# A change to a kernel

A Trainium2 kernel in raw Bass. Each change is traced through the code before it is run; then its result is given, and at the end why.

## The inputs

The reference program's inputs, by name, type and shape:

~~~text
x: float32 [4, 2048, 512]
ctx_1024: float32 [4, 154, 512]
g_xattn: float32 [1]
g_ffn: float32 [1]
L0_xattn_Wq: float32 [512, 512]
L0_xattn_Wk: float32 [512, 512]
L0_xattn_Wv: float32 [512, 512]
L0_xattn_Wo: float32 [512, 512]
L0_ffn_W_r: float32 [512, 512]
L0_ffn_W_k: float32 [512, 512]
L0_ffn_W_v: float32 [512, 512]
L0_ffn_mu_r: float32 [512]
L0_ffn_mu_k: float32 [512]
~~~

## The kernel

This version passes the check below. Parts that the changes do not touch are left out, as marked.

~~~python
from contextlib import ExitStack
import concourse.bass as bass
from concourse import mybir
F32 = mybir.dt.float32
F32R = mybir.dt.float32r
F16 = mybir.dt.float16
ALU = mybir.AluOpType
ACT = mybir.ActivationFunctionType
AX = mybir.AxisListType
HI, LO = 0, 1
PRODUCTS = ((HI, HI), (HI, LO), (LO, HI))
def flamingo_block(nc, x, ctx_columns, g_xattn, g_ffn, Wq, Wk, Wv, Wo, W_r, W_k, W_v, mu_r, mu_k, out):
    B, T, D = x.shape
    H = 16
    DH = D // H
    P = 128
    C = D // P
    G = H // 4
    N = 512
    TT = N // P
    BLOCKS = B * T // N
# ... lines 22 to 26 left out
    EPS = 1e-5
# ... lines 28 to 34 left out
    with ExitStack() as ctx:
        def sb(name, shape, dt):
            return ctx.enter_context(nc.sbuf_tensor(name, shape, dt))
        def psum(name):
            return ctx.enter_context(nc.psum_tensor(name, [P, 512], F32))
        def sem(name):
            return ctx.enter_context(nc.semaphore(name))
        def as_loaded(name):
            with nc.sbuf_tensor(f"{name}_loaded", [P, 2, C, N], F32) as whole:
                return whole[:, LO, :, :]
        def parts(name):
            return as_loaded(name), sb(name, [P, 2, C, N], F32R)
        (WqT_loaded, WqT), (WoT_loaded, WoT), (WrT_loaded, WrT), (WkT2_loaded, WkT2), (WvT2_loaded, WvT2) = (
            parts(n) for n in ("WqT", "WoT", "WrT", "WkT2", "WvT2"))
# ... lines 49 to 51 left out
        with nc.sbuf_tensor("x2_before", [P, C * N], F32), nc.sbuf_tensor("x2", [P, C, N + 1], F32) as x2:
            pass
        buf2 = sb("buf2", [P, 2, C, N], F32R)
        sb("x2_end", [P, 2 * C], F32)
        buf3_loaded, buf3 = parts("buf3")
        buf4 = sb("buf4", [P, 2, C, N], F32R)
        k_all = sb("k_all", [P, G, S], F32R)
        k_low = sb("k_low", [P, G, P], F32R)
        k_tail = sb("k_tail", [P, 2, G, 4, TAIL], F32R)
        v_main = sb("v_main", [P, 2, D], F16)
        v_tail = sb("v_tail", [P, 2, G, 4, TAIL], F16)
        ones_main = sb("ones_main", [P, DH], F16)
        ones_tail = sb("ones_tail", [P, 4, DH], F16)
        xa = sb("xa", [P, TT, D], F32)
        x1 = sb("x1", [P, TT, D], F32)
        pq = sb("pq", [P, 5, 2, N], F16)
        place = sb("place", [P, 8, N], F32)
        mm = sb("mm", [P, TT, P], F32)
        mT = sb("mT", [P, N], F32R)
        tail_rows = sb("tail_rows", [P, B], F32)
        ident = sb("ident", [P, P], F32)
        negsel = sb("negsel", [P, G, P], F32R)
        mask = sb("mask", [P, 1], F32)
        minus_half = sb("minus_half", [P, 1], F32)
        flag = sb("flag", [P, BLOCKS], F32)
        carry = sb("carry", [P, C], F32)
        mu = sb("mu", [P, 2, C], F32)
# ... lines 79 to 84 stand in the diff
        nm = sb("nm", [P, 2, TT], F32)
        nb = sb("nb", [P, 2, TT], F32)
        eps = sb("eps", [P, 1], F32)
        recip = sb("recip", [P, N // 32], F32)
        k2 = (place[:, 0, :], place[:, 1, :])
        th = (place[:, 4, :], place[:, 2, :])
        kept = place[:, 3, :]
        attn32 = place[:, 5, :]
        diff = place[:, 4:8, :]
        xn2 = (xa[:, 0, :], xa[:, 1, :])
        q32 = (xa[:, 2, :], xa[:, 3, :], xa[:, 2, :], xa[:, 3, :])
        xk_end, xr_end = xnT, buf4
        k2_end = [place[:, c % 2, N // 2 * (c // 2):N // 2 * (c // 2 + 1)] for c in range(C)]
        th_end = [buf3_loaded[:, t, :] for t in range(TT)]
        s_bank = [psum(f"s_bank{n}") for n in range(4)]
        o_bank, d_bank = psum("o_bank"), psum("d_bank")
        g_bank = [psum(f"g_bank{n}") for n in range(2)]
        ident_ready, heads_ready, tails_ready, mask_ready, consts_ready = (
# ... lines 103 to 122 left out
        x1_loaded = [sem(f"x1_loaded{t}") for t in range(TT)]
        out_stored = [sem(f"out_stored{t}") for t in range(TT)]
        bn_ready, mean_ready, var_eps_ready, rstd_ready, norm_ready = (
            [sem(f"{n}{which}") for which in (1, 2)]
            for n in ("bn_ready", "mean_ready", "var_eps_ready", "rstd_ready", "norm_ready"))
        dve_small = sem("dve_small")
        xn1_ready = sem("xn1_ready")
        xn2_ready = sem("xn2_ready")
        xT_done, xT_hi, xT_lo = sem("xT_done"), sem("xT_hi"), sem("xT_lo")
        q_done, q_hi, q_copied, q_lo = sem("q_done"), sem("q_hi"), sem("q_copied"), sem("q_lo")
        max_done = sem("max_done")
        reduced = sem("reduced")
        mT_done, mT_ready = sem("mT_done"), sem("mT_ready")
        scores_done = sem("scores_done")
        p_hi, p_full, p_lo = sem("p_hi"), sem("p_full"), sem("p_lo")
        av_done = sem("av_done")
        d_turned, recip_ready, recip_spread, attn32_ready = (
            sem(n) for n in ("d_turned", "recip_ready", "recip_spread", "attn32_ready"))
        attn_hi, attn_lo = sem("attn_hi"), sem("attn_lo")
        wo_done, x1_ready = sem("wo_done"), sem("x1_ready")
        x2_done, x2_ready = sem("x2_done"), sem("x2_ready")
# ... lines 144 to 149 stand in the diff
        xk_lo, xr_lo = sem("xk_lo"), sem("xr_lo")
        k_done, k2_ready, k2_hi, k2_lo = (sem(n) for n in ("k_done", "k2_ready", "k2_hi", "k2_lo"))
        relu_ready = [sem("relu01_ready"), sem("relu23_ready")]
        out_last = sem("out_last")
        r_done, th_ready, v_done, u_ready, out_ready = (sem(n) for n in ("r_done", "th_ready", "v_done", "u_ready", "out_ready"))
        SCORE_UNITS = G * 5
        score_bank = [s_bank[n % 4] for _ in range(G) for n in range(5)]
        ROUNDS = [[(g, t) for t in range(3)] for g in range(3)] + [[(g, 3) for g in range(3)], [(3, t) for t in range(3)], [(3, 3)]]
        MAX_UNITS = 4 * len(ROUNDS)
        LAST = BLOCKS - 1
        xT_bank = [d_bank, s_bank[1], s_bank[2], s_bank[3]]
        x2_bank = [(o_bank, d_bank)[t % 2] for t in range(TT)]
        mT_bank = o_bank
        xk_bank = [(o_bank, d_bank)[c % 2] for c in range(C)]
        xr_bank = [d_bank, d_bank, o_bank, d_bank]
        K_BANK = R_BANK = V_BANK = WO_BANK = [g_bank[n] for n in (0, 1, 0, 1)]
        HALF = N // 2
        K_END = s_bank[0:2] + s_bank[3:4] + g_bank[0:1]
        R_END = [g_bank[1], d_bank, g_bank[1], d_bank]
        V_END = [s_bank[2], o_bank, s_bank[0], s_bank[1]]
# ... lines 170 to 175 stand in the diff
        late = ((Wo, WoT, WoT_loaded), (W_k, WkT2, WkT2_loaded), (W_v, WvT2, WvT2_loaded), (W_r, WrT, WrT_loaded))
        weights = early + late
        gate_of = {len(early): gate[:, 2:3], len(early) + 2: gate[:, 3:4]}
        EARLY_UNITS, ALL_UNITS = C * len(early), C * len(weights)
        def units(n):
            return range(C * n, C * n + C)
        ctx_loaded_at, ctx_parts = (buf3_loaded, xnT_loaded), (buf3, xnT)
        TILES, FIRST_TILE = (2, 3), (0, 2)
        KV = [(0, "k", g) for g in range(G)] + [(0, "v", m) for m in range(2)] + [
            (1, "k", 0), (1, "k", 1), (1, "v", 0), (1, "k", 2), (1, "v", 1), (1, "k", 3), (1, "v", 2)]
        KV_UNITS, FIRST_LATER = len(KV), G + 2
        LATER_STORES = [16 * (B - 1) if kind == "k" else 16 for _, kind, _ in KV[G + 2:]]
        kv_bank = s_bank[0:3] + s_bank[0:1] + [o_bank, d_bank] + [g_bank[n % 2] for n in range(7)]
        k_stage = place[:, 0:3, :].rearrange("p a n -> p (a n)").bitcast(F32R).rearrange("p (h s n) -> p h s n", h=2, s=2)
        first_keys = x1[:, :, :].bitcast(F32R).rearrange("p a n -> p (a n)").rearrange("p (s g n) -> p s g n", s=2, g=G)
        def v_stage(m):
            return place[:, (4, 7, 6)[m], :].bitcast(F16).rearrange("p (s n) -> p s n", s=2)
# ... lines 193 to 204 left out
        def half(h):
            return slice(HALF * h, HALF * h + HALF)
        def halves(h):
            return LAST * C + C * h
# ... lines 209 to 214 left out
        def _(sp):
            def load_weight(u, signal):
                sp.dma_start(w_loaded(u), weights[u // C][0][P * (u % C):P * (u % C) + P, :]).then_inc(signal, 16)
            def load_ctx(item):
                first, last = P * FIRST_TILE[item], P * (FIRST_TILE[item] + TILES[item])
                sp.dma_start(ctx_loaded_at[item][:, :, 0:last - first],
                             ctx_columns[:, first:last].rearrange("(c p) n -> p c n", p=P)).then_inc(ctx_loaded[item], 16)
# ... lines 222 to 252 left out
            def load_x1(i, t):
                sp.dma_start(x1[:, t, :], x_tiles[i, t]).then_inc(x1_loaded[t], 16)
# ... lines 255 to 270 left out
            def store_out(i, t):
                sp.wait_ge(out_ready, i * TT + t + 1)
                sp.dma_start(out_tiles[i, t], x1[:, t, :] if t < TT - 1 else kept).then_inc(out_stored[t], 16)
            def keep_x1(i):
                later(sp, out_stored[TT - 1], 16 * i)
                sp.wait_ge(xn2_last, i + 1)
                sp.dma_start(kept, x1[:, TT - 1, :]).then_inc(x1_kept, 16)
# ... lines 278 to 299 left out
            def step(i, ffn, pre):
                if pre:
# ... lines 302 to 328 left out
                if pre:
# ... lines 330 to 334 left out
                if pre:
# ... lines 336 to 340 left out
            with sp.Fori(1, BLOCKS - 1) as i:
                step(i, True, True)
            step(BLOCKS - 1, True, False)
            for t in range(TT - 1):
                store_out(BLOCKS - 1, t)
            sp.wait_ge(out_last, 1)
            sp.dma_start(out_tiles[BLOCKS - 1, TT - 1], kept).then_inc(out_stored[TT - 1], 16)
            for t in range(TT):
                sp.wait_ge(out_stored[t], 16 * BLOCKS)
        @block.gpsimd
        def _(pool):
# ... lines 352 to 366 left out
            link(nc.gpsimd.memset(ones_tail[:, :, :], 1.0))
            link(nc.gpsimd.affine_select(out=ones_tail[:, :, :], in_=ones_tail[:, :, :], compare_op=ALU.is_ge, fill=0.0,
                                         base=-OVER, pattern=[[-DH, 4], [0, DH]], channel_multiplier=1))
            link(nc.gpsimd.affine_select(out=ones_tail[:, :, :], in_=ones_tail[:, :, :], compare_op=ALU.is_ge, fill=0.0,
                                         base=DH - 1, pattern=[[DH, 4], [0, DH]], channel_multiplier=-1))
            link(nc.gpsimd.memset(tail_rows[:, :], 1.0))
            link(nc.gpsimd.affine_select(out=tail_rows[:, :], in_=tail_rows[:, :], compare_op=ALU.is_ge, fill=0.0,
                                         base=-OVER, pattern=[[-DH, B]], channel_multiplier=1))
            nc.gpsimd.affine_select(out=tail_rows[:, :], in_=tail_rows[:, :], compare_op=ALU.is_ge, fill=0.0,
                                    base=DH - 1, pattern=[[DH, B]], channel_multiplier=-1).then_inc(tails_ready, 1)
            pool.wait_ge(heads_ready, 1)
            link(nc.gpsimd.memset(eps[:, :], EPS))
            pool.wait_ge(ident_ready, 1)
            link(nc.gpsimd.memset(flag[:, 0:BLOCKS:PER_BATCH], 0.0))
            link(nc.gpsimd.memset(carry[:, :], 0.0))
            link(nc.gpsimd.memset(mm[:, :, :], 0.0))
            link(nc.gpsimd.memset(k_tail[:].bitcast(F32), 0.0))
            nc.gpsimd.memset(v_tail[:, :, :, :, :], 0.0).then_inc(consts_ready, 1)
# ... lines 385 to 392 stand in the diff
                    return
                pool.wait_ge(rstd_ready[which], n)
                nc.gpsimd.tensor_tensor(nb[:, which, t:t + 1], nm[:, which, t:t + 1], rstd[:, which, t:t + 1], ALU.mult).then_inc(norm_ready[which], 1)
            def first_column(i):
                later(pool, r_done, i * TT)
                later(pool, carry_ready, i)
                nc.gpsimd.tensor_tensor(x2[:, :, 0], carry[:, :], flag[:, bass.ds(i, 1)].to_broadcast([P, C]), ALU.mult).then_inc(x2_first, 1)
            def difference(i, t):
                pool.wait_ge(x2_ready, i * TT + t + 1)
                if t == 0:
                    pool.wait_ge(x2_first, i + 1)
                    pool.wait_ge(attn_hi, (i + 1) * G)
                tokens, before = slice(1 + P * t, 1 + P * t + P), slice(P * t, P * t + P)
                nc.gpsimd.tensor_tensor(diff[:, :, before], x2[:, :, tokens], x2[:, :, before], ALU.subtract).then_inc(diff_ready, 1)
            def q_low(i, g):
                pool.wait_ge(q_copied, i * G + g + 1)
                nc.gpsimd.tensor_tensor(buf4[:, LO, g, :], q32[g], buf4[:, HI, g, :].bitcast(F32), ALU.subtract).then_inc(q_lo, 1)
            def k2_square(i, c):
                wait_relu(pool, i, c)
                nc.gpsimd.tensor_tensor(k2[c % 2], k2[c % 2], k2[c % 2], ALU.mult).then_inc(k2_ready, 1)
# ... lines 413 to 415 left out
            def attn_low(i, g):
                pool.wait_ge(attn_hi, i * G + g + 1)
                nc.gpsimd.tensor_tensor(buf3[:, LO, g, :], attn32, buf3[:, HI, g, :].bitcast(F32), ALU.subtract).then_inc(attn_lo, 1)
            def output(i, t):
# ... lines 420 to 422 left out
                rows = x1[:, t, :] if t < TT - 1 else kept
                nc.gpsimd.tensor_tensor(rows, th[t % 2], rows, ALU.add).then_inc(out_ready, 1)
# ... lines 425 to 461 left out
            def step(i, ffn, pre):
                if ffn:
                    k2_parts(i - 1)
                if pre:
                    norm(0, i + 1, 0)
                    norm(0, i + 1, 1)
                for g in range(1, G):
# ... lines 469 to 471 left out
                    if pre:
# ... lines 473 to 475 left out
                if pre:
# ... lines 477 to 483 left out
                if not pre:
# ... lines 485 to 497 left out
            with pool.Fori(1, BLOCKS - 1) as i:
                step(i, True, True)
            step(BLOCKS - 1, True, False)
            output(LAST - 1, TT - 1)
            norm(1, LAST, 0)
            norm(1, LAST, 1)
            difference(LAST, 0)
            norm(1, LAST, 2)
            difference(LAST, 2)
            norm(1, LAST, 3)
            difference(LAST, 3)
            for h in range(2):
                for c in range(C):
                    n = halves(h) + c + 1
                    pool.wait_ge(relu_ready[0], 2 * LAST + C * h + c + 1)
                    nc.gpsimd.tensor_tensor(k2_end[c], k2_end[c], k2_end[c], ALU.mult).then_inc(k2_ready, 1)
                    pool.wait_ge(k2_hi, n)
                    nc.gpsimd.tensor_tensor(buf1[:, LO, c, half(h)], k2_end[c], buf1[:, HI, c, half(h)].bitcast(F32),
                                            ALU.subtract).then_inc(k2_lo, 1)
            for t in range(TT - 1):
                pool.wait_ge(u_ready, LAST * TT + t + 2)
                nc.gpsimd.tensor_tensor(x1[:, t, :], th_end[t], x1[:, t, :], ALU.add).then_inc(out_ready, 1)
        @block.scalar
        def _(act):
# ... lines 522 to 563 left out
            def norm2(i, t, pre):
                if t >= 2:
                    act.wait_ge(x2_done, i * TT + t - 1)
                elif pre:
                    act.wait_ge(xT_done, (i + 1) * TT + t + 1)
                act.wait_ge(norm_ready[1], i * (TT - 1) + t + 1)
                nc.scalar.activation(xn2[t % 2], x1[:, t, :], ACT.Identity, bias=nb[:, 1, t:t + 1],
# ... lines 571 to 611 left out
            def attn_high(i, g):
                act.wait_ge(attn32_ready, i * G + g + 1)
                high(buf3[:, HI, g, :], attn32, attn_hi)
# ... lines 615 to 628 left out
            def xk_high(i, c):
                mix_high(i, buf3, c, xk_bank, xk_mixed, xk_hi)
# ... lines 631 to 656 left out
            def step(i, ffn, pre):
# ... lines 658 to 682 left out
                for g in range(1, G):
# ... lines 684 to 688 left out
                    if pre and g == 3:
# ... lines 690 to 699 left out
                    if pre:
                        for t in ((0, 1), (2, 3), ())[g - 1]:
                            norm1(i + 1, t)
                if pre:
# ... lines 704 to 706 left out
                if not pre:
# ... lines 708 to 713 left out
                for t in range(TT):
                    if t < TT - 1:
                        norm2(i, t, pre)
                    x2_copy(i, t)
                if pre:
# ... lines 719 to 722 left out
            with act.Fori(1, BLOCKS - 1) as i:
                step(i, True, True)
            step(BLOCKS - 1, True, False)
            def end_high(dst, h, c, mixed_ready, hi_ready):
                act.wait_ge(mixed_ready, halves(h) + c + 1)
                high(dst[:, HI, c, half(h)], MIX_END[c % 2][:, half(h)], hi_ready)
# ... lines 729 to 732 left out
            def end_relu(h, c):
# ... lines 734 to 736 left out
                nc.scalar.activation(k2_end[c], K_END[c][:, half(h)], ACT.Relu).then_inc(relu_ready[0], 1)
            def end_k2_high(h, c):
                act.wait_ge(k2_ready, halves(h) + c + 1)
                high(buf1[:, HI, c, half(h)], k2_end[c], k2_hi)
            def end_tanh(t):
                act.wait_ge(r_done, LAST * TT + t + 1)
                nc.scalar.activation(th_end[t], R_END[t][:, :], ACT.Tanh, scale=0.5).then_inc(th_ready, 1)
            def end_x2_copy(t):
                act.wait_ge(x2_done, LAST * TT + t + 1)
                later(act, r_done, LAST * TT)
                nc.scalar.activation(x2[:, :, 1 + P * t:1 + P * t + P],
                                     X2_END[t][:, :].rearrange("p (c n) -> p c n", c=C), ACT.Copy).then_inc(x2_ready, 1)
            norm2(LAST, 0, False)
            norm2(LAST, 1, False)
# ... lines 751 to 753 left out
            norm2(LAST, 2, False)
# ... lines 755 to 777 left out
        def _(dve):
# ... lines 779 to 782 left out
            def weight_low(units):
                for u in units:
                    dve.wait_ge(w_hi, u + 1)
                    if u // C in gate_of:
                        nc.vector.scalar_tensor_tensor(w_part(u, LO), w_loaded(u), gate_of[u // C], w_part(u, HI).bitcast(F32),
                                                       ALU.mult, ALU.subtract).then_inc(w_lo, 1)
# ... lines 789 to 795 left out
            def kv_low_part(u):
                dve.wait_ge(kv_hi, u + 1)
                if KV[u] == (0, "v", 0):
                    nc.vector.scalar_tensor_tensor(kv_place(u, LO), kv_product(u), mask[:, :], kv_place(u, HI),
                                                   ALU.mult, ALU.subtract).then_inc(kv_lo, 1)
# ... lines 801 to 804 left out
            def moments(which, i, t, src):
                nc.vector.bn_stats(stats[:, which, t, :], src).then_inc(bn_ready[which], 1)
                dve.wait_ge(bn_ready[which], i * TT + t + 1)
                nc.vector.tensor_scalar(nm[:, which, t:t + 1], stats[:, which, t, 1:2], stats[:, which, t, 4:5], -0.5,
                                        ALU.add, ALU.mult).then_inc(mean_ready[which], 1)
                nc.vector.bn_aggr(mv[:, which, t, :], stats[:, which, t, :]).then_inc(mean_ready[which], 1)
# ... lines 811 to 827 left out
            def xT_low(i, t):
                dve.wait_ge(xT_hi, i * TT + t + 1)
                cols = slice(P * t, P * t + P)
                src = xT_bank[t][:, :].rearrange("p (c n) -> p c n", c=C)
                nc.vector.tensor_tensor(xnT[:, LO, :, cols], src, xnT[:, HI, :, cols].bitcast(F32), ALU.subtract).then_inc(xT_lo, 1)
            def reduce_max(i, r, heads=range(4)):
                (g, t), pairs = ROUNDS[r][0], len(ROUNDS[r])
                for j in heads:
                    if r == j == 0:
                        later(dve, mT_done, i)
                    dve.wait_ge(max_done, i * MAX_UNITS + 4 * r + j + 1)
                    scores = s_bank[j][:, 0:S * pairs].rearrange("p (n s) -> p n s", n=pairs)
                    column = TAIL * j + g
                    maxima = mm[:, t:t + pairs, column] if ROUNDS[r][-1][1] > t else mm[:, t, column:column + pairs]
                    nc.vector.reduce_max(maxima, scores, AX.X).then_inc(reduced, 1)
# ... lines 843 to 845 left out
            def attend(i, g):
# ... lines 847 to 855 left out
                dve.wait_ge(recip_ready, n)
                nc.vector.transpose(attn32, recip[:, :, None].to_broadcast([P, N // 32, 32])).then_inc(recip_spread, 1)
                dve.wait_ge(recip_spread, n)
                nc.vector.tensor_tensor(attn32, o_bank[:, :], attn32, ALU.mult).then_inc(attn32_ready, 1)
            def k_relu(i, c, bank=K_BANK):
                dve.wait_ge(k_done, i * C + c + 1)
                dve.wait_ge(k2_lo, i * C + c - 1)
                nc.vector.tensor_scalar(k2[c % 2], bank[c][:, :], 0.0, None, ALU.max).then_inc(relu_ready[1], 1)
            def gated(i, t, bank):
                dve.wait_ge(th_ready, i * TT + t + 1)
                dve.wait_ge(v_done, i * TT + t + 1)
                nc.vector.scalar_tensor_tensor(th[t % 2], th[t % 2], 1.0, bank[:, :], ALU.add, ALU.mult).then_inc(u_ready, 1)
            def residual(i, t, whole=True):
                dve.wait_ge(x1_loaded[t], 16 * (i + 1))
                dve.wait_ge(wo_done, i * TT + t + 1)
                nc.vector.tensor_tensor(x1[:, t, :], WO_BANK[t][:, :], x1[:, t, :], ALU.add).then_inc(x1_ready, 1)
                if whole:
                    moments2(i, t)
# ... lines 874 to 879 stand in the diff
                dve.wait_ge(x2_done, i * TT + t - 1)
                nc.vector.tensor_scalar(xn2[t % 2], x1[:, t, :], mv[:, 1, t, 0:1], rstd[:, 1, t:t + 1],
                                        ALU.subtract, ALU.mult).then_inc(xn2_last, 1)
            def difference_last(i, half):
                if half == 0:
                    dve.wait_ge(diff_ready, (i + 1) * (TT - 1))
                    dve.wait_ge(x2_half, i + 1)
                else:
                    dve.wait_ge(x2_ready, (i + 1) * TT)
                chunks = slice(2 * half, 2 * half + 2)
                nc.vector.tensor_tensor(diff[:, chunks, N - P:N], x2[:, chunks, N - P + 1:N + 1], x2[:, chunks, N - P:N],
                                        ALU.subtract).then_inc(diff_last[half], 1)
            def keep_carry(i):
                dve.wait_ge(x2_ready, (i + 1) * TT)
                dve.wait_ge(x2_first, i + 1)
                nc.vector.tensor_copy(carry[:, :], x2[:, :, N]).then_inc(carry_ready, 1)
            def mix_k(i, c):
                if c % 2 == 0:
# ... lines 898 to 900 left out
                nc.vector.scalar_tensor_tensor(xk_bank[c][:, :], diff[:, c, :], mu[:, 1, c:c + 1], x2[:, c, 0:N], ALU.mult, ALU.add).then_inc(xk_mixed, 1)
            def mix_r(i, c, queries=True):
# ... lines 903 to 908 left out
                nc.vector.scalar_tensor_tensor(xr_bank[c][:, :], diff[:, c, :], mu[:, 0, c:c + 1], x2[:, c, 0:N], ALU.mult, ALU.add).then_inc(xr_mixed, 1)
# ... lines 910 to 914 left out
            def xk_low(i, c):
                mix_low(i, buf3, c, xk_bank, xk_hi, xk_lo)
# ... lines 917 to 920 left out
            nc.vector.tensor_scalar(gate[:, 2:3], gate_tanh[:, 0:1], 1.0, None, ALU.mult).then_inc(dve_small, 1)
            nc.vector.tensor_scalar(gate[:, 3:4], gate_tanh[:, 1:2], 0.5, None, ALU.mult).then_inc(dve_small, 1)
# ... lines 923 to 928 left out
            def step(i, ffn, pre):
# ... lines 930 to 958 left out
                if pre:
                    moments1(i + 1, 0)
                    moments1(i + 1, 1)
                for g in range(1, G):
# ... lines 963 to 969 left out
                    if pre and g == 3:
# ... lines 971 to 980 left out
                    if pre and g == 1:
                        moments1(i + 1, 2)
                        moments1(i + 1, 3)
                if pre:
                    for t in range(1, TT):
                        xT_low(i + 1, t)
                attend(i, G - 1)
                if not pre:
                    return
                reduce_max(i + 1, 0)
                if not ffn:
                    weight_low(units(5)[:2])
                reduce_max(i + 1, 1)
                if not ffn:
                    weight_low(units(5)[2:])
                reduce_max(i + 1, 2)
                residual(i, 0)
                reduce_max(i + 1, 3, (0, 1))
# ... lines 999 to 1005 stand in the diff
                difference_last(i, 1)
                mix_k(i, 1)
                xk_low(i, 0)
                if ffn:
                    gated(i - 1, TT - 1, V_BANK[TT - 1])
                xk_low(i, 1)
                mix_k(i, 2)
                mix_k(i, 3)
                xk_low(i, 2)
                xk_low(i, 3)
                keep_carry(i)
            step(0, False, True)
            with dve.Fori(1, BLOCKS - 1) as i:
                step(i, True, True)
            step(BLOCKS - 1, True, False)
            def end_difference(part):
                dve.wait_ge(x2_ready, LAST * TT + 2)
# ... lines 1023 to 1025 left out
            def end_mix(h, c, m, column, mixed_ready):
                dve.wait_ge(diff_ready, LAST * (TT - 1) + (1, 3)[h])
                dve.wait_ge(diff_last[c // 2], LAST + 1)
# ... lines 1029 to 1032 left out
                nc.vector.scalar_tensor_tensor(MIX_END[c % 2][:, half(h)], diff[:, c, half(h)], mu[:, column, c:c + 1],
                                               x2[:, c, half(h)], ALU.mult, ALU.add).then_inc(mixed_ready, 1)
# ... lines 1035 to 1038 left out
            def end_low(dst, h, c, hi_ready, lo_ready):
                dve.wait_ge(hi_ready, halves(h) + c + 1)
                low(dst[:, LO, c, half(h)], MIX_END[c % 2][:, half(h)], dst[:, HI, c, half(h)], lo_ready)
            def end_k_low(h, c):
                end_low(xk_end, h, c, xk_hi, xk_lo)
            def end_r_low(h, c):
                end_low(xr_end, h, c, xr_hi, xr_lo)
            def end_gated(t):
                dve.wait_ge(th_ready, LAST * TT + t + 1)
                dve.wait_ge(v_done, LAST * TT + t + 1)
                nc.vector.scalar_tensor_tensor(th_end[t], th_end[t], 1.0, V_END[t][:, :], ALU.add, ALU.mult).then_inc(u_ready, 1)
            gated(LAST - 1, TT - 1, V3_END)
            for t in range(3):
                residual(LAST, t)
            end_difference(0)
            end_k_mix(0, 0)
            end_difference(1)
            end_k_mix(0, 1)
            end_k_low(0, 0)
            residual(LAST, 3, False)
            end_k_low(0, 1)
            end_k_mix(0, 2)
# ... lines 1061 to 1067 stand in the diff
            norm2_last(LAST)
            end_r_low(0, 1)
            end_r_mix(0, 2)
            end_r_mix(0, 3)
            end_r_low(0, 2)
            end_r_low(0, 3)
            for mix, rest in ((end_k_mix, end_k_low), (end_r_mix, end_r_low)):
                for c in (0, 2):
                    mix(1, c)
                    mix(1, c + 1)
                    rest(1, c)
                    rest(1, c + 1)
            for t in range(TT):
                end_gated(t)
            dve.wait_ge(x1_kept, 16 * BLOCKS)
            dve.wait_ge(u_ready, BLOCKS * TT + 1)
            nc.vector.tensor_tensor(kept, th_end[TT - 1], kept, ALU.add).then_inc(out_last, 1)
        @block.tensor
        def _(pe):
            def product(dst, stationary, moving, chunks, before=None):
                for c in range(chunks):
                    if before:
                        before(c)
                    for n, (s, m) in enumerate(PRODUCTS):
                        ins = nc.tensor.matmul(dst, stationary(s, c), moving(m, c), start=(c, n) == (0, 0),
                                               stop=(c, n) == (chunks - 1, len(PRODUCTS) - 1))
                return ins
# ... lines 1095 to 1098 left out
            def cols(n):
                return slice(P * n, P * n + P)
            def rows(j):
                return slice(DH * j, DH * j + DH)
            def keys_or_values(u, before=None):
                item, kind, n = KV[u]
                if u == 0:
                    pe.wait_ge(ctx_lo, TILES[0])
                elif u == 3:
                    pe.wait_ge(kv_lo, 1)
                elif u == G:
                    pe.wait_ge(w_lo_pool, C)
                elif u == FIRST_LATER:
                    pe.wait_ge(ctx_lo_pool, TILES[1])
                    pe.wait_ge(q_copied, G)
                elif u > FIRST_LATER + 1:
                    pe.wait_ge(kv_lo, u - 1)
                if kind == "k":
                    product(kv_product(u), lambda s, c: buf1[:, s, c, cols(n)], lambda m, c: ctx_parts[item][:, m, c, 0:P * TILES[item]], C,
                            (lambda c: pe.wait_ge(w_lo, c + 1)) if u == 0 else None).then_inc(kv_done, 1)
                else:
                    product(kv_product(u), lambda s, c: ctx_parts[item][:, s, c, cols(n)], lambda m, c: buf2[:, m, c, :], C,
                            before).then_inc(kv_done, 1)
            for u in range(G):
                keys_or_values(u)
            def xT(i, t, loop):
                pe.wait_ge(xn1_ready, i * TT + t + 1)
                if loop and t == 0:
                    pe.wait_ge(attn32_ready, i * G - 1)
# ... lines 1128 to 1134 stand in the diff
                        pe.wait_ge(first_tails, FIRST_TAILS)
                    later(pe, p_lo, i * SCORE_UNITS)
# ... lines 1137 to 1142 stand in the diff
                        ins = nc.tensor.matmul(s_bank[j][:, S * n:S * n + S], buf4[rows(j), HI, g, cols(t)], k_all[rows(j), g, :],
                                               start=True, stop=True)
                        if n == len(ROUNDS[r]) - 1:
                            ins.then_inc(max_done, 1)
            def query(i, g, loop, before=None):
                if not loop:
                    later(pe, q_copied, g - 1)
                product(Q_BANK[g][:, :], lambda s, c: WqT[:, s, c, cols(g)], lambda m, c: xnT[:, m, c, :], C,
                        before).then_inc(q_done, 1)
            def maxima_transposed(i):
                pe.wait_ge(reduced, (i + 1) * MAX_UNITS)
                later(pe, x2_ready, i * TT - 1)
                transposed(mT_bank, [mm[:, t, :] for t in range(TT)]).then_inc(mT_done, 1)
            def head_scores(i, g):
                if g:
                    pe.wait_ge(p_lo, i * SCORE_UNITS + 5 * g)
                pe.wait_ge(q_lo, i * G + g + 1)
                for k, (s, q) in enumerate(PRODUCTS):
                    for j in range(4):
                        keys = k_all[rows(j), g, 0:P] if s == HI else k_low[rows(j), g, :]
                        nc.tensor.matmul(s_bank[j][:, :], keys, buf4[rows(j), q, g, :], start=k == 0, stop=False)
                if g == 0:
                    pe.wait_ge(mT_ready, i + 1)
                for j in range(4):
                    nc.tensor.matmul(s_bank[j][:, :], negsel[rows(j), g, DH * j:DH * j + 1].to_broadcast([DH, P]), mT[rows(j), :],
                                     start=False, stop=True).then_inc(scores_done, 1)
            def tail_scores(i, g):
                pe.wait_ge(p_lo, i * SCORE_UNITS + 5 * g + 1)
                for k, (s, q) in enumerate(PRODUCTS):
                    nc.tensor.matmul(s_bank[0][:, :], k_tail[:, s, g, :, :].rearrange("p j s -> p (j s)"), buf4[:, q, g, :],
                                     start=k == 0, stop=False)
                nc.tensor.matmul(s_bank[0][:, :], negsel[:, g, :], mT[:, :], start=False, stop=True).then_inc(scores_done, 1)
            def values(i, g, pre):
# ... lines 1176 to 1180 left out
                elif g == G - 1 and pre:
# ... lines 1182 to 1189 left out
                    for q in (HI, LO):
                        for j in range(4):
                            one = ones_main[:, :] if n == 0 else ones_tail[:, j, :]
                            ins = nc.tensor.matmul(d_bank[rows(j), :], one, pq[:, 4 if n else j, q, :],
                                                   start=(n, q) == (0, HI), stop=(n, q) == (1, LO))
                ins.then_inc(av_done, 1)
            def project(i, t, pre, before=None):
                def whole(c):
                    if before:
                        before(c)
                    if t == 0:
                        pe.wait_ge(attn_lo, i * G + c + 1)
                if t >= 2:
                    pe.wait_ge(x1_ready, i * TT + t - 1)
                elif pre:
                    pe.wait_ge(q_copied, (i + 1) * G + t + 2)
                elif t == 0:
# ... lines 1207 to 1213 stand in the diff
                else:
                    pe.wait_ge(xn2_last, i + 1)
                if t < 2:
                    pe.wait_ge(attn32_ready, (i + 1) * G)
                else:
                    pe.wait_ge(x2_ready, i * TT + t - 1)
                transposed(x2_bank[t], [xn2[t % 2][:, cols(c)] for c in range(C)]).then_inc(x2_done, 1)
            def ffn_k(i, columns, before=None):
                if columns == (0, 1):
                    pe.wait_ge(q_copied, (i + 1) * G + 4)
                else:
                    wait_relu(pe, i, columns[0] - 2)
                for e in range(C):
                    if before:
                        before(e)
                    pe.wait_ge(xk_lo, i * C + e + 1)
                    for c in columns:
                        if e == 0 and c == 1:
                            pe.wait_ge(u_ready, i * TT + 1)
                        for n, (s, m) in enumerate(PRODUCTS):
                            ins = nc.tensor.matmul(K_BANK[c][:, :], WkT2[:, s, e, cols(c)], buf3[:, m, e, :],
# ... lines 1235 to 1237 left out
            def ffn_r(i, t):
# ... lines 1239 to 1242 left out
                product(R_BANK[t][:, :], lambda s, c: buf2[:, s, c, cols(t)], lambda m, c: WrT[:, m, c, :], C,
                        (lambda c: pe.wait_ge(xr_lo, i * C + c + 1)) if t == 0 else None).then_inc(r_done, 1)
            def ffn_v(i, t, beside=None):
                if t == TT - 1:
                    pe.wait_ge(x1_ready, (i + 2) * TT)
# ... lines 1248 to 1250 left out
            def v_product(i, t, bank, before=None):
                if t == 0:
                    pe.wait_ge(k2_lo, (i + 1) * C)
                product(bank[:, :], lambda s, c: buf1[:, s, c, cols(t)], lambda m, c: WvT2[:, m, c, :], C, before).then_inc(v_done, 1)
            def at(chunk, what):
                return lambda c: what() if c == chunk else None
            for t in range(TT):
                if t in (1, 2):
                    pe.wait_ge(kv_lo, t + 1)
                xT(0, t, False)
            pe.wait_ge(w_lo, 2 * C)
            pe.wait_ge(xT_hi, TT)
            for n, (s, m) in enumerate(((HI, HI), (LO, HI), (HI, LO))):
                if m == LO:
                    pe.wait_ge(xT_lo, TT)
                for c in range(C):
                    ins = nc.tensor.matmul(Q_BANK[0][:, :], WqT[:, s, c, cols(0)], xnT[:, m, c, :], start=(n, c) == (0, 0),
                                           stop=(n, c) == (len(PRODUCTS) - 1, C - 1))
            ins.then_inc(q_done, 1)
            query(0, 1, False, at(1, lambda: maxima(0, 0)))
# ... lines 1271 to 1277 stand in the diff
                    maxima(i, 5)
                    ffn_k(i - 1, (2,), before=at(2, lambda: maxima_transposed(i)))
                else:
                    keys_or_values(G + 1, at(3, lambda: maxima(i, 5)))
                    maxima_transposed(i)
                head_scores(i, 0)
                if ffn:
                    ffn_k(i - 1, (3,))
                else:
                    keys_or_values(FIRST_LATER)
                tail_scores(i, 0)
                if ffn:
                    ffn_r(i - 1, 0)
                else:
                    keys_or_values(FIRST_LATER + 1)
                values(i, 0, pre)
                head_scores(i, 1)
                if ffn:
                    ffn_r(i - 1, 1)
                else:
                    keys_or_values(FIRST_LATER + 2)
# ... lines 1299 to 1301 left out
                else:
                    keys_or_values(FIRST_LATER + 3)
                values(i, 1, pre)
# ... lines 1305 to 1307 left out
                else:
                    keys_or_values(FIRST_LATER + 4)
# ... lines 1310 to 1312 left out
                else:
                    keys_or_values(FIRST_LATER + 5)
                values(i, 2, pre)
# ... lines 1316 to 1318 left out
                else:
                    keys_or_values(KV_UNITS - 1)
                if pre:
# ... lines 1322 to 1325 left out
                if pre:
                    for t in range(1, TT):
                        xT(i + 1, t, True)
                values(i, 3, pre)
# ... lines 1330 to 1333 left out
                if pre:
# ... lines 1335 to 1340 left out
                    query(i + 1, 1, True, at(2, lambda: maxima(i + 1, 0)))
                    pe.wait_ge(q_copied, (i + 1) * G + 1)
                    query(i + 1, 2, True, at(3, lambda: maxima(i + 1, 1)))
                    project(i, 0, pre, at(3, lambda: maxima(i + 1, 2)))
                    project(i, 1, pre)
                    project(i, 2, pre, at(0, lambda: maxima(i + 1, 3)))
                    x2_transposed(i, 0)
                    project(i, 3, pre)
                    x2_transposed(i, 1)
                    pe.wait_ge(x1_ready, i * TT + 3)
                    query(i + 1, 3, True, at(3, lambda: x2_transposed(i, 2)))
# ... lines 1352 to 1356 left out
                    maxima(i + 1, 4)
            step(0, False, True)
            with pe.Fori(1, BLOCKS - 1) as i:
                step(i, True, True)
            step(BLOCKS - 1, True, False)
            def end_x2_transposed(t):
                if t < TT - 1:
                    pe.wait_ge(xn2_ready, LAST * (TT - 1) + t + 1)
                else:
                    pe.wait_ge(xn2_last, LAST + 1)
                if t < 2:
                    pe.wait_ge(attn32_ready, BLOCKS * G)
                else:
                    pe.wait_ge(x2_ready, LAST * TT + t)
                transposed(X2_END[t], [xn2[t % 2][:, cols(c)] for c in range(C)]).then_inc(x2_done, 1)
            def end_k(h, before):
                if h == 0:
                    pe.wait_ge(x1_ready, LAST * TT + 3)
                else:
                    pe.wait_ge(relu_ready[0], 2 * LAST + C)
                for e in range(C):
                    before(e)
                    pe.wait_ge(xk_lo, halves(h) + e + 1)
                    for c in range(C):
                        for n, (s, m) in enumerate(PRODUCTS):
                            ins = nc.tensor.matmul(K_END[c][:, half(h)], WkT2[:, s, e, cols(c)], xk_end[:, m, e, half(h)],
# ... lines 1383 to 1385 left out
            def end_r(t):
                if t == 0:
                    pe.wait_ge(x1_ready, BLOCKS * TT)
                elif t == 1:
                    pe.wait_ge(x2_ready, BLOCKS * TT)
                else:
                    pe.wait_ge(th_ready, LAST * TT + t - 1)
                product(R_END[t][:, :], lambda s, c: xr_end[:, s, c, cols(t)], lambda m, c: WrT[:, m, c, :], C,
                        lambda c: pe.wait_ge(xr_lo, halves(t // 2) + c + 1)).then_inc(r_done, 1)
            def end_v(t):
                if t < 2:
                    pe.wait_ge(xr_lo, halves(1) + C)
                else:
                    pe.wait_ge(relu_ready[0], 2 * LAST + C + t - 1)
                product(V_END[t][:, :], lambda s, c: buf1[:, s, c, cols(t)], lambda m, c: WvT2[:, m, c, :], C,
                        lambda c: pe.wait_ge(k2_lo, halves(t // 2) + c + 1)).then_inc(v_done, 1)
            product(V3_END[:, :], lambda s, c: buf1[:, s, c, cols(TT - 1)], lambda m, c: WvT2[:, m, c, :], C).then_inc(v_done, 1)
            for t in range(2):
                project(LAST, t, False)
            project(LAST, 2, False, at(2, lambda: end_x2_transposed(0)))
            project(LAST, 3, False, at(2, lambda: end_x2_transposed(1)))
            end_k(0, at(1, lambda: end_x2_transposed(2)))
# ... lines 1408 to 1435 left out
~~~

## The check

Each version is built for the chip and then run in the instruction-level simulator with its race detector on. The run must end, and the outputs must be finite and agree with the reference within bounds. A version can fail by a data race, a semaphore race, a deadlock, NaN or inf, wrong values, a read of memory that it has not written, or a refusal by the build. The simulator fills memory that was never written with NaN and refuses most reads of bytes that still belong to an earlier tile.

## Change 1, to the kernel above

~~~diff
--- before.py
+++ after.py
@@ -79,6 +79,7 @@
         gate = sb("gate", [P, 4], F32)
         gate_tanh = sb("gate_tanh", [P, 2], F32)
         stats = sb("stats", [P, 2, TT, 6], F32)
+        stats_last = sb("stats_last", [P, 2, 6], F32)
         mv = sb("mv", [P, 2, TT, 2], F32)
         ve = sb("ve", [P, 2, TT], F32)
         rstd = sb("rstd", [P, 2, TT], F32)
@@ -144,6 +145,8 @@
         x2_first, carry_ready = sem("x2_first"), sem("carry_ready")
         diff_ready = sem("diff_ready")
         xn2_last, x2_half = sem("xn2_last"), sem("x2_half")
+        wo_half, x1_half, bn_half, mean_last, aggregated = (
+            sem(n) for n in ("wo_half", "x1_half", "bn_half", "mean_last", "aggregated"))
         diff_last = [sem("diff_last01"), sem("diff_last23")]
         xk_mixed, xk_hi = sem("xk_mixed"), sem("xk_hi")
         xr_mixed, xr_hi = sem("xr_mixed"), sem("xr_hi")
@@ -170,6 +173,7 @@
         V3_END = s_bank[2]
         MIX_END = [s_bank[2], o_bank]
         X2_END = [o_bank, d_bank, d_bank, d_bank]
+        WO_LAST = [s_bank[0], g_bank[1]]
         Q_BANK = [g_bank[n] for n in (1, 0, 1, 0)]
         K_LOADS, V_LOADS, FIRST_TAILS = 7, 5, 5
         early = ((Wk, buf1, buf1_loaded), (Wq, WqT, WqT_loaded), (Wv, buf2, buf2_loaded))
@@ -385,8 +389,9 @@
             def norm(which, i, t):
                 n = i * TT + t + 1
                 last = which == 1 and t == TT - 1
-                pool.wait_ge(mean_ready[which], 2 * n)
-                nc.gpsimd.tensor_tensor(ve[:, which, t:t + 1], mv[:, which, t, 1:2], eps[:, :], ALU.add).then_inc(var_eps_ready[which], 1)
+                if not last:
+                    pool.wait_ge(mean_ready[which], 2 * n)
+                    nc.gpsimd.tensor_tensor(ve[:, which, t:t + 1], mv[:, which, t, 1:2], eps[:, :], ALU.add).then_inc(var_eps_ready[which], 1)
                 pool.wait_ge(var_eps_ready[which], n)
                 nc.gpsimd.tensor_tensor(rstd[:, which, t:t + 1], ve[:, which, t:t + 1], minus_half[:, :], ALU.pow).then_inc(rstd_ready[which], 1)
                 if last:
@@ -874,6 +879,29 @@
             def moments2(i, t):
                 dve.wait_ge(x1_ready, i * TT + t + 1)
                 moments(1, i, t, x1[:, t, :])
+            def aggregate_last(i, values, first, second):
+                nc.vector.tensor_scalar(nm[:, 1, TT - 1:TT], first, second, -0.5, ALU.add, ALU.mult).then_inc(mean_last, 1)
+                nc.vector.bn_aggr(mv[:, 1, TT - 1, :], values).then_inc(aggregated, 1)
+                dve.wait_ge(aggregated, i + 1)
+                nc.vector.tensor_scalar(ve[:, 1, TT - 1:TT], mv[:, 1, TT - 1, 1:2], EPS, None, ALU.add).then_inc(var_eps_ready[1], 1)
+            def residual_last(i):
+                t = TT - 1
+                dve.wait_ge(x1_loaded[t], 16 * (i + 1))
+                for h in range(2):
+                    if h == 0:
+                        dve.wait_ge(wo_half, i + 1)
+                    else:
+                        dve.wait_ge(wo_done, i * TT + t + 1)
+                    nc.vector.tensor_tensor(x1[:, t, half(h)], WO_LAST[h][:, half(h)], x1[:, t, half(h)],
+                                            ALU.add).then_inc((x1_half, x1_ready)[h], 1)
+                    if h == 0:
+                        dve.wait_ge(x1_half, i + 1)
+                    else:
+                        dve.wait_ge(x1_ready, i * TT + t + 1)
+                    nc.vector.bn_stats(stats_last[:, h, :], x1[:, t, half(h)]).then_inc((bn_half, bn_ready[1])[h], 1)
+                dve.wait_ge(bn_half, i + 1)
+                dve.wait_ge(bn_ready[1], i * TT + t + 1)
+                aggregate_last(i, stats_last[:, :, :], stats_last[:, 0, 1:2], stats_last[:, 1, 1:2])
             def norm2_last(i):
                 t = TT - 1
                 dve.wait_ge(rstd_ready[1], i * TT + t + 1)
@@ -999,7 +1027,7 @@
                 residual(i, 1)
                 reduce_max(i + 1, 3, (2, 3))
                 residual(i, 2)
-                residual(i, 3)
+                residual_last(i)
                 norm2_last(i)
                 difference_last(i, 0)
                 mix_k(i, 0)
@@ -1061,7 +1089,10 @@
             end_k_mix(0, 3)
             end_k_low(0, 2)
             end_k_low(0, 3)
-            moments2(LAST, 3)
+            dve.wait_ge(x1_ready, BLOCKS * TT)
+            nc.vector.bn_stats(stats[:, 1, TT - 1, :], x1[:, TT - 1, :]).then_inc(bn_ready[1], 1)
+            dve.wait_ge(bn_ready[1], BLOCKS * TT)
+            aggregate_last(LAST, stats[:, 1, TT - 1, :], stats[:, 1, TT - 1, 1:2], stats[:, 1, TT - 1, 4:5])
             end_r_mix(0, 0)
             end_r_mix(0, 1)
             end_r_low(0, 0)
@@ -1128,7 +1159,7 @@
                 elif loop:
                     pe.wait_ge(p_lo, i * SCORE_UNITS - 4 + t)
                 transposed(xT_bank[t], [xa[:, t, cols(c)] for c in range(C)]).then_inc(xT_done, 1)
-            def maxima(i, r):
+            def maxima(i, r, first=False):
                 if r == 0:
                     pe.wait_ge(k_loaded, 16 * K_LOADS * (i + 1) - 16 * FIRST_TAILS)
                     if isinstance(i, int) and i == 0:
@@ -1137,6 +1168,8 @@
                     pe.wait_ge(xT_lo, (i + 1) * TT)
                 else:
                     pe.wait_ge(reduced, i * MAX_UNITS + 4 * r)
+                if not first and r == 4:
+                    pe.wait_ge(x1_half, i)
                 pe.wait_ge(q_hi, i * G + ROUNDS[r][-1][0] + 1)
                 for n, (g, t) in enumerate(ROUNDS[r]):
                     for j in range(4):
@@ -1207,7 +1240,13 @@
                     pe.wait_ge(u_ready, i * TT)
                 else:
                     pe.wait_ge(th_ready, i * TT)
-                product(WO_BANK[t][:, :], lambda s, c: buf3[:, s, c, cols(t)], lambda m, c: WoT[:, m, c, :], C, whole).then_inc(wo_done, 1)
+                if t < TT - 1 or not pre:
+                    product(WO_BANK[t][:, :], lambda s, c: buf3[:, s, c, cols(t)], lambda m, c: WoT[:, m, c, :], C, whole).then_inc(wo_done, 1)
+                else:
+                    pe.wait_ge(reduced, (i + 1) * MAX_UNITS + 13)
+                    for h in range(2):
+                        product(WO_LAST[h][:, half(h)], lambda s, c: buf3[:, s, c, cols(t)], lambda m, c: WoT[:, m, c, half(h)],
+                                C).then_inc((wo_half, wo_done)[h], 1)
             def x2_transposed(i, t):
                 if t < TT - 1:
                     pe.wait_ge(xn2_ready, i * (TT - 1) + t + 1)
@@ -1271,7 +1310,7 @@
             query(0, 2, False, at(1, lambda: maxima(0, 1)))
             query(0, 3, False, at(1, lambda: maxima(0, 2)))
             maxima(0, 3)
-            keys_or_values(G, at(3, lambda: maxima(0, 4)))
+            keys_or_values(G, at(3, lambda: maxima(0, 4, True)))
             def step(i, ffn, pre):
                 if ffn:
                     ffn_k(i - 1, (0, 1))
~~~

### Trace

1. The diff, hunk by hunk.
- New SBUF tensor `stats_last` [P, 2, 6] F32, 48 bytes per partition.
- Five new semaphores: `wo_half`, `x1_half`, `bn_half`, `mean_last`, `aggregated`.
- `WO_LAST = [s_bank[0], g_bank[1]]`.
- Pool `norm`: for which == 1 and t == 3 the wait on `mean_ready` and the `ve` instruction go; the wait on `var_eps_ready[1]` stays.
- DVE: `aggregate_last` and `residual_last` are added. They write `nm`, `mv`, `ve` column 3, and increment `var_eps_ready[1]`.
- DVE `step`: `residual(i, 3)` becomes `residual_last(i)`. The tail replaces `moments2(LAST, 3)` with explicit statistics and `aggregate_last`.
- PE `maxima`: a wait on `x1_half` for round 4, off for the first call.
- PE `project`: tile 3 with `pre` is split into two column halves in two banks, behind a wait on `reduced`.
- The call `maxima(0, 4, True)`.

2. Does the first half overwrite live scores in `s_bank[0]`? `ROUNDS` has six entries, so `MAX_UNITS` is 24. Round 3, head 0 is the 13th reduction of block i+1. `pe.wait_ge(reduced, (i + 1) * MAX_UNITS + 13)` covers that read: 37 for i = 0, 61 for i = 1. DVE issues `reduce_max(i + 1, 3, (0, 1))` before `residual(i, 1)`, and PE issued `maxima(i+1, 3)` inside `project(i, 2)`, so this wait is reachable.

3. Does round 4 overwrite the half product before DVE reads it? `maxima(i + 1, 4)` waits for `x1_half` at i+1, which the h == 0 addition increments. For block 0 the `True` argument skips the wait, as no product preceded it. This is closed by `pe.wait_ge(x1_half, i)`.

4. `g_bank[1]`, second half: `project` with t == 3 still waits `x1_ready` at 4i+2, after residual 1 read that bank. The later `ffn_k(i, (0, 1))` waits `xk_lo` at 4i+1 before writing. `xk_low(i, 0)` stands on DVE after `residual_last(i)`, which waited for its own `x1_ready` before `bn_stats`. While DVE reads half 0 in `s_bank[0]`, PE writes another bank. The Trainium skill's PSUM page says collisions are per bank and quadrant, so the halves do not collide. Each half starts and stops its own group in its own bank, so clearing the bank's bits harms no open group.

5. Operands: `stats_last[:, 0, 1:2]` is a [P, 1] scalar of F32, as `stats` was. Both halves of `stats_last` are written before `bn_aggr`, with waits on `bn_half` at i+1 and `bn_ready[1]` at 4i+4. In the tail, `bn_ready[1]` at 4·BLOCKS matches one increment per tile. `ve` column 3 is written on DVE, and `EPS` is an immediate. No uninitialised read appears here.

6. Does `mean_ready[1]` still count what Pool expects? `moments` adds two per tile, and Pool waits `pool.wait_ge(mean_ready[which], 2 * n)` with n = 4i+t+1. Before the change a block gave 8. Now tile 3 adds nothing to it: `aggregate_last` increments `mean_last` and `aggregated` instead. Block 0 gives 2, 4, 6, and Pool waits 2, 4, 6, which works. In block 1 DVE gives 8, 10, 12, while Pool waits 10, 12, 14. No further increment comes before block 2. The old count of 8 shows that no unseen line adds any.

7. The consequence in block 1: `norm(1, 1, 2)` waits for 14. ScalarE `norm2(1, 2)` needs `norm_ready[1]` at 6, which never comes. PE waits for `xn2_ready` in `x2_transposed(1, 2)`, and DVE waits in `norm2_last(1)` for `rstd_ready[1]` at 8, which Pool would give in `norm(1, 1, 3)`. DVE cannot reach `residual(2, 0)`. The cycle is a hang, provided that the run gets to block 1.

8. Does `var_eps_ready[1]` stay unambiguous in block 0? It now has two incrementing engines: Pool for tiles 0 to 2 and DVE for tile 3. Pool runs the `ve` addition for tile 2 with an increment and then `pool.wait_ge(var_eps_ready[which], n)` with n = 3. The intended order is Pool 1, 2, 3 and DVE 4.

9. Is the DVE increment held until Pool's third? `residual_last(0)` waits on `x1_loaded[3]`, `wo_half`, `wo_done`, `x1_half`, `x1_ready`, `bn_half`, `bn_ready[1]` and `aggregated`. The PE product behind `wo_half` follows `x2_transposed(0, 0)`, which depends on `norm(1, 0, 0)` only. `project(0, 3)` itself waits on `x1_ready` at 2 and `reduced` at 37. Nothing in this chain depends on `norm(1, 0, 2)`, or on tile 1's.

10. The value by hand: with Pool at 2 and its tile 2 addition in flight, DVE can add its increment and make 3. Pool's wait for 3 then passes without the tile 2 write being known complete, and `pow` may read `ve[:, 1, 2:3]` early. The Trainium skill's GPSIMD page states that a Pool instruction's completion gates whatever waits on its semaphore and does not hold back the next Pool instruction. One wait can therefore be met by two unordered increments. The timing probably favours Pool, but no edge enforces it.

11. The kernel elsewhere keeps one semaphore per engine for such pairs (`w_lo` and `w_lo_pool`, `diff_ready` and `diff_last`, `xn2_ready` and `xn2_last`). `var_eps_ready[1]` breaks that pattern.

12. Weighing: the bank moves and the split product close. Two faults remain. The count of `mean_ready[1]` hangs every schedule in block 1. The shared `var_eps_ready[1]` is unordered in block 0 on every schedule as far as ordering edges go, and a race detector looks at edges, so it should be met before the hang. The forecast is a semaphore race, with deadlock as the alternative if the detector only notices actual timings.

Verdict before the run: it fails with a semaphore race (chance of passing: 3 in 100).

### Result

The version failed with a semaphore race.

~~~text
SemaphoreRace: DVE (I-1957) increments semaphore 166:var_eps_ready2 from 3 to 4 and is not ordered after Pool (I-538)'s wait for it >= 2, which can be met by Pool (I-536) (incremented it to 2) and also by this update: on hardware the wait may pass after either.
~~~

## Trying a fix

Steps 8 to 11 found the shared `var_eps_ready[1]`, named `var_eps_ready2` in the message; the reported pair is Pool's tile 1 wait for 2 and DVE's tile 3 increment from 3 to 4. Steps 6 and 7 found the `mean_ready[1]` count. Both need per-producer counting.

~~~diff
--- before.py
+++ after.py
@@ -390,8 +390,11 @@
                 n = i * TT + t + 1
                 last = which == 1 and t == TT - 1
-                if not last:
-                    pool.wait_ge(mean_ready[which], 2 * n)
+                if last:
+                    pool.wait_ge(mean_last, 2 * (i + 1))
+                else:
+                    done = i * (TT - which) + t + 1
+                    pool.wait_ge(mean_ready[which], 2 * done)
                     nc.gpsimd.tensor_tensor(ve[:, which, t:t + 1], mv[:, which, t, 1:2], eps[:, :], ALU.add).then_inc(var_eps_ready[which], 1)
-                pool.wait_ge(var_eps_ready[which], n)
+                    pool.wait_ge(var_eps_ready[which], done)
                 nc.gpsimd.tensor_tensor(rstd[:, which, t:t + 1], ve[:, which, t:t + 1], minus_half[:, :], ALU.pow).then_inc(rstd_ready[which], 1)
                 if last:
@@ -884,5 +887,5 @@
                 nc.vector.bn_aggr(mv[:, 1, TT - 1, :], values).then_inc(aggregated, 1)
                 dve.wait_ge(aggregated, i + 1)
-                nc.vector.tensor_scalar(ve[:, 1, TT - 1:TT], mv[:, 1, TT - 1, 1:2], EPS, None, ALU.add).then_inc(var_eps_ready[1], 1)
+                nc.vector.tensor_scalar(ve[:, 1, TT - 1:TT], mv[:, 1, TT - 1, 1:2], EPS, None, ALU.add).then_inc(mean_last, 1)
             def residual_last(i):
                 t = TT - 1
~~~

`var_eps_ready[1]` becomes Pool's alone, three per block, and `mean_ready[1]` gives six, as Pool now waits. `mean_last` gains two per block from DVE, and DVE adds again only after Pool's `rstd_ready[1]`, so no later increment can meet Pool's wait. No semaphore or space is added. The remaining risk is a fault in the split product or in the two-group `bn_aggr`, hidden until now, or a left-out line that counts either semaphore. Chance of passing: 85 in 100.

The patched version passed the check.

The run confirms that the race is gone and that every block now completes with values in bounds, though the patched version was not run on a chip. The patch cures both faults and adds no needless ordering: `mean_last` carries DVE's two increments per block, and the split product and DVE's `ve` addition stay. It gives up nothing of the change. The run tested both hunks together, so neither the new thresholds nor the new signal is proven alone. No printed line calls for another such repair.

## Why change 1 failed

The deciding rule is the one behind the message: a wait for a count may pass after any increment that can also meet it and that is ordered neither after that wait nor after the increments it counted. Before the change Pool alone incremented `var_eps_ready[1]`, one step before each of its own waits, so its program order protected them.

Harm on a chip from the reported pair is unclear: the `ve` addition and `pow` use the same partitions, and the stale read on the Trainium skill's GPSIMD page concerns partitions that a different core wrote. The stall over `mean_ready[1]` would harm a chip, by the code's counts.

The trace in hindsight. Steps 8 and 9 decided it: two incrementing engines, and a DVE chain that depends on neither tile 1's nor tile 2's norm. Step 10 works the tile 2 wait for 3, while the message names the wait for 2; step 9 had covered tile 1. Recounted and holding: reductions 37 and 61, the block 1 supply of `mean_ready[1]` at 8, 10, 12 against waits for 10, 12, 14, and `norm_ready[1]` at 6. Step 10 leaves out that the GPSIMD page's stale read needs a different core. The first result settles that the checker judges ordering edges, since its own schedule reached 4 in the intended order. Step 7's hang was never seen, as the race came first; the patched version mends the count as well, so its pass does not test that step. Step 7 leans on `xn2_ready` signalling and on Pool's norm order, both partly left out.

To carry over. When an increment of a counted semaphore is added or moves to another engine, check that it is ordered after every wait on that semaphore that does not count it, or after the increments which that wait counted, and recount each threshold per block on every semaphore that gained or lost an increment.
